# A change to a kernel

A Trainium2 kernel in raw Bass. Each change is traced through the code before it is run; then its result is given, and at the end why.

## The inputs

From the reference program:

~~~python
kernel_name = 'mk_macaron_d4_jaxref_r8_1ab274'
~~~

The reference program's inputs, by name, type and shape:

~~~text
L0_attn_x: float32 [1, 2048, 128]
L0_attn_w_qkv: float32 [128, 384]
L0_attn_w_out: float32 [128, 128]
L0_attn_pos_bias: float32 [44, 16]
L0_attn_scale_embed: float32 [44, 8]
L0_attn_if_gain: float32 [16]
L0_ffn_w_gate: float32 [352, 128]
L0_ffn_w_up: float32 [352, 128]
L0_ffn_w_down: float32 [128, 352]
L1_attn_wq: float32 [128, 128]
L1_attn_bq: float32 [128]
L1_attn_wk: float32 [128, 128]
L1_attn_bk: float32 [128]
L1_attn_wv: float32 [128, 128]
L1_attn_bv: float32 [128]
L1_attn_wo: float32 [128, 128]
L1_attn_bo: float32 [128]
L1_ffn_wqkv: float32 [2, 128, 1536]
L1_ffn_q_scale: float32 [2, 64]
L1_ffn_k_scale: float32 [2, 64]
L1_ffn_wo: float32 [2, 512, 128]
L1_ffn_ln_g: float32 [2, 128]
L1_ffn_ln_b: float32 [2, 128]
L1_ffn_w1: float32 [2, 128, 682]
L1_ffn_b1: float32 [2, 682]
L1_ffn_w2: float32 [2, 341, 128]
L1_ffn_b2: float32 [2, 128]
L2_attn_Wq: float32 [128, 128]
L2_attn_bq: float32 [128]
L2_attn_Wk: float32 [128, 128]
L2_attn_bk: float32 [128]
L2_attn_Wv: float32 [128, 128]
L2_attn_bv: float32 [128]
L2_attn_Wo: float32 [128, 128]
L2_attn_bo: float32 [128]
L2_ffn_w_router: float32 [8, 128]
L2_ffn_w1: float32 [128, 2048]
L2_ffn_w2: float32 [2048, 128]
L3_attn_Wq: float32 [128, 128]
L3_attn_bq: float32 [128]
L3_attn_Wk: float32 [128, 128]
L3_attn_bk: float32 [128]
L3_attn_Wv: float32 [128, 128]
L3_attn_bv: float32 [128]
L3_attn_Wp: float32 [128, 128]
L3_attn_bp: float32 [128]
L3_attn_rel_bias_table: float32 [32, 16]
L3_ffn_Wr: float32 [128, 8]
L3_ffn_br: float32 [8]
L3_ffn_W1: float32 [8, 128, 512]
L3_ffn_b1: float32 [8, 512]
L3_ffn_W2: float32 [8, 512, 128]
L3_ffn_b2: float32 [8, 128]
~~~

## The kernel

This version passes the check below. Parts that the changes do not touch are left out, as marked.

~~~python
from contextlib import ExitStack
import numpy as np
import concourse.bass as bass
from concourse import mybir
ALU = mybir.AluOpType
ACT = mybir.ActivationFunctionType
AXX = mybir.AxisListType.X
F32 = mybir.dt.float32
BF16 = mybir.dt.bfloat16
I32 = mybir.dt.int32
N = 2048
NT = 16
OFFS = list(range(41)) + [128, 48, 192]
NJ = len(OFFS)
# ... lines 15 to 19 left out
def const_arrays():
# ... lines 21 to 47 left out
    sc = np.power(base[None, :], power[:, None]).astype(f)
# ... lines 49 to 78 left out
class Queue:
    def __init__(self, sem):
        self.sem, self.count, self.items, self.waited = sem, 0, [], {}
    def wait(self, *tokens):
        for t in tokens:
# ... lines 84 to 87 left out
            elif self.waited.get(t[0].num, 0) < t[1]:
                self.waited[t[0].num] = t[1]
                self.items.append(lambda e, t=t: e.wait_ge(t[0], t[1]))
    def do(self, fn, *tokens):
        self.wait(*tokens)
        self.count += 1
        self.items.append(lambda e: fn(e).then_inc(self.sem, 1))
        return (self.sem, self.count)
    def now(self):
        return (self.sem, self.count) if self.count else None
    def tt(self, o, a, b, op, *w):
        return self.do(lambda e: e.tensor_tensor(o, a, b, op), *w)
    def ts(self, o, a, s1, s2, op0, op1, *w):
        if op1 is None:
            return self.do(lambda e: e.tensor_scalar(o, a, s1, None, op0), *w)
        return self.do(lambda e: e.tensor_scalar(o, a, s1, s2, op0, op1), *w)
    def stt(self, o, a, s, b, op0, op1, *w):
        return self.do(lambda e: e.scalar_tensor_tensor(o, a, s, b, op0, op1), *w)
# ... lines 106 to 109 left out
    def act(self, o, a, f, *w, bias=0.0, scale=1.0, acc=None):
        return self.do(lambda e: e.activation(o, a, f, bias=bias, scale=scale, accum_out=acc), *w)
# ... lines 112 to 115 left out
    def mm(self, parts, *w):
        def fn(e):
            for o, l, r, a, z in parts:
                last = e.matmul(o, l, r, start=a, stop=z, skip_group_check=True)
            return last
        return self.do(fn, *w)
    def tr(self, parts, ident, *w):
        def fn(e):
            for o, a in parts:
                k = a.shape[0]
                last = e.transpose(o, a, ident[0:k, 0:k])
            return last
        return self.do(fn, *w)
class DmaSem:
    def __init__(self, sem):
        self.sem, self.count = sem, 0
    def load(self, q, o, a, *w):
        q.wait(*w)
        self.count += 16
        q.items.append(lambda e: e.dma_start(o, a).then_inc(self.sem, 16))
        return (self.sem, self.count)
class Arena:
    def __init__(self, t, size):
        self.t, self.size, self.at = t, size, 0
    def f32(self, *shape, parts=128):
        n = int(np.prod(shape))
        a = self.t[0:parts, self.at:self.at + n]
        self.at += n + (n & 1)
        assert self.at <= self.size, ("arena", self.at, self.size)
        return shaped(a, shape)
    def bf16(self, *shape, parts=128):
        n = int(np.prod(shape))
        m = (n + 1) // 2
        a = self.t[0:parts, self.at:self.at + m].bitcast(BF16)
        self.at += m + (m & 1)
        assert self.at <= self.size, ("arena", self.at, self.size)
# ... lines 152 to 158 left out
def bc(a, shape, *at):
    for x in at:
        a = a.unsqueeze(x)
    return a.broadcast_to(list(shape))
class Prog:
    pass
def build(nc, I, out, scr):
    ctx = ExitStack()
    with ctx:
        def sb(name, n):
            return ctx.enter_context(nc.sbuf_tensor(name, [128, n], F32))
        def sem(name):
            return ctx.enter_context(nc.semaphore(name))
        g = Prog()
        g.I, g.scr = I, scr
        g.X = shaped(sb("X", 2048)[:, :], (NT, 128))
        g.XN = shaped(sb("XN", 2048)[:, :], (NT, 128))
        g.XT = sb("XT", 2052)
        g.C = sb("C", 128 * 4 + 16 + 128)
        g.identb = ctx.enter_context(nc.sbuf_tensor("identb", [128, 128], BF16))
        g.st = shaped(sb("st", 96)[:, :], (NT, 6))
        g.mv = shaped(sb("mv", 32)[:, :], (NT, 2))
        g.rs = sb("rs", 16)
        g.half = sb("halves", 16)
        g.wr = Arena(sb("WR", 4200), 4200)
        g.ar = Arena(sb("AR", 41500), 41500)
        ps = ctx.enter_context(nc.psum_tensor("ps", [128, 4096], F32))
        g.ps = ps
        g.bank = [ps[:, 512 * b:512 * b + 512] for b in range(8)]
# ... lines 188 to 193 stand in the diff
        g.d_x, g.d_c, g.d_w, g.d_out, g.d_scr, g.d_w2 = (
            DmaSem(sem(n)) for n in ("d_x", "d_c", "d_w", "d_out", "d_scr", "d_w2"))
        g.d_st = [DmaSem(sem("d_st%d" % i)) for i in range(2)]
        g.d_ms = [DmaSem(sem("d_ms%d" % i)) for i in range(4)]
        g.d_ps = [DmaSem(sem("d_ps%d" % i)) for i in range(4)]
        g.d_h, g.d_r, g.d_b = (DmaSem(sem(n)) for n in ("d_h", "d_r", "d_b"))
        g.t_x = g.d_x.load(S, g.X, I["L0_attn_x"])
        g.t_c = g.d_c.load(S, g.C[:, :], I["c_mats"])
        g.ident, g.anti, g.shift, g.carry = (g.C[:, 128 * i:128 * i + 128] for i in range(4))
        g.blk = g.C[:, 512:528]
        g.blk8 = g.C[:, 528:656]
        g.t_half = V.fill(g.half[:, :], -0.5)
        P.wait(g.t_c)
        stages = [l0_ffn, l0_attn, l0_ffn, l1_ffn, l1_attn, l1_ffn,
                  l2_ffn, l2_attn, l2_ffn, l3_ffn, l3_attn, l3_ffn]
        for k, stage in enumerate(stages):
# ... lines 210 to 215 stand in the diff
        @block.vector
        def _(e):
            for f in V.items:
                f(e)
        @block.scalar
        def _(e):
            for f in A.items:
                f(e)
        @block.gpsimd
        def _(e):
            for f in G.items:
                f(e)
        @block.tensor
        def _(e):
            for f in P.items:
                f(e)
        @block.sync
        def _(e):
# ... lines 234 to 239 stand in the diff
        q.wait(*tokens)
    g.free = [None] * 8
def statistics(g, src, c, *w):
    V, G = g.V, g.G
    ts = [V.do(lambda e, k=k: e.bn_stats(g.st[:, 4 * c + k, :], src[k]), *w) for k in range(4)]
    for k in range(4):
        t = V.do(lambda e, k=k: e.bn_aggr(g.mv[:, 4 * c + k, :], g.st[:, 4 * c + k, :]), ts[k])
    cols = slice(4 * c, 4 * c + 4)
    t = V.ts(g.rs[:, cols], g.mv[:, cols, 1], 1e-5, None, ALU.add, None, t)
    return G.tt(g.rs[:, cols], g.rs[:, cols], g.half[:, cols], ALU.pow, t, g.t_half)
def center(g, src, dst, c, t):
    return [g.V.ts(dst[k], src[k], g.mv[:, 4 * c + k, 0:1], g.rs[:, 4 * c + k:4 * c + k + 1], ALU.subtract, ALU.mult, t)
            for k in range(4)]
def settled(g, c, *w):
    if g.last:
# ... lines 255 to 261 left out
def centred(g):
    while g.waiting:
        c, x, t = g.waiting.pop(0)
# ... lines 265 to 281 left out
def turn(g, src, dst, ready, scale=None, bias=None, shifted=False, banks=(0, 1)):
    A, V, P = g.A, g.V, g.P
    out = []
    for c in range(4):
# ... lines 286 to 288 left out
        cols = slice(512 * c, 512 * c + 512)
        if shifted:
            a = A.act(dst[0:64, cols], g.bank[b][0:64, :], ACT.Copy, t)
# ... lines 292 to 301 left out
def quant_scale(g, src, ng, m, *w):
    V = g.V
# ... lines 304 to 306 left out
    ts = V.ts(s, s, -(2.0 ** 22) / 6.0, -(2.0 ** 22) * 1e-12, ALU.mult, ALU.min, t)
# ... lines 308 to 310 left out
    V = g.V
# ... lines 312 to 318 left out
    return g.A.act(m[2], m[0], ACT.Copy, t, scale=2.0 ** 22)
def l0_ffn(g):
    V, A, G, P, S = g.V, g.A, g.G, g.P, g.S
    ar = g.ar
    tn = None
    if not g.l0_ready:
        g.l0_ready = True
        g.wr.at = 0
        g.wgu = g.wr.f32(704)
        g.wdt = g.wr.f32(3, 128)
        W = ar.f32(1120)
        wq = W[:, 0:768].rearrange("p (a b) -> p a b", a=6)
# ... lines 331 to 340 left out
        t, ts = quant_scale(g, w3, 70, m, t)
# ... lines 342 to 353 left out
    HT = ar.f32(2, 4, 3, 128)
# ... lines 355 to 358 left out
    tT = [None] * 4
# ... lines 360 to 364 left out
    def scale_x(c):
        t, ts = quant_scale(g, x4(c), 32, mx[c % 2], tn[4 * c:4 * c + 4])
# ... lines 367 to 371 left out
        g.free[b] = tT[c] = A.act(g.XT[:, 512 * c:512 * c + 512], g.bank[b], ACT.Copy, t)
    def up(c, k):
# ... lines 374 to 376 left out
        tg = P.mm([(g.bank[b][:, 0:352], lt, g.wgu[:, 0:352], True, True)], g.free[b], tT[c])
        tu = P.mm([(g.bank[b + 1][:, 0:352], lt, g.wgu[:, 352:704], True, True)], g.free[b + 1])
        g.free[b] = A.act(SG[:, i % 2, :], g.bank[b][:, 0:352], ACT.Silu, tg, sgfree[i % 2])
# ... lines 380 to 391 left out
        g.free[b] = ty[c, k] = A.act(HT[0:96, c % 2, k, 2, :], g.bank[b][0:96, 256:384], ACT.Copy, t)
# ... lines 393 to 400 left out
    def round_h(c, ready, pieces):
        a, b, cc, s, r = mh
        ci = cc.bitcast(I32)
        t, ts = ready
# ... lines 405 to 423 left out
    th = gate(*u[1])
    round_x(3, r[3])
    for c in range(4):
        t, ts = quant_scale(g, h3[c % 3], 88, mh, th)
# ... lines 428 to 441 left out
        if c < 3:
            u = [up(c + 1, k) for k in (2, 3)]
            gate(*u[0])
            th = gate(*u[1])
# ... lines 446 to 451 left out
def l0_attn(g):
    V, A, G, P, S = g.V, g.A, g.G, g.P, g.S
    ar = g.ar
    I = g.I
    W = ar.f32(512)
# ... lines 457 to 462 left out
    W2 = ar.f32(NJ, 32)
# ... lines 464 to 484 left out
    tw = g.d_w.load(S, sel32, I["c_sel"])
# ... lines 486 to 489 left out
    tT = turn(g, g.XN, g.XT, tn)
# ... lines 491 to 505 left out
    g.free[2] = g.free[3] = [g.free[2], g.free[3]]
# ... lines 507 to 540 left out
    def soft_steps(c):
        flat = "p a b -> p (a b)"
        tkn = {}
        def lift(k):
            v = g.ps[:, 1024:1024 + 704]
            parts = [(v[:, 128 * gr:min(704, 128 * gr + 128)],
# ... lines 547 to 630 left out
    order = sorted((a + (b - a) * (i + 0.5) / len(x), k, i) for k, (x, a, b) in enumerate(lists) for i in range(len(x)))
    for _, k, i in order:
        lists[k][0][i]()
class Steps:
# ... lines 635 to 637 left out
        self.all, self.by, self.token, self.bank = [], {}, {}, {}
        self.left = {b: [] for b in self.banks}
    def add(self, key, q, us, rank, emit, after, opens=0, closes=None, table=None):
# ... lines 641 to 644 left out
    def order(self):
        todo = sorted(self.all, key=lambda s: s["rank"])
        done, free, table = {}, {}, {}
        idle, held = {b: 0.0 for b in self.banks}, {}
        out = []
        while todo:
            best = None
            for s in todo:
# ... lines 653 to 663 left out
                if best is None or t < best[0] - 1e-9:
                    best = (t, s, b)
            t, s, b = best
            todo.remove(s)
# ... lines 668 to 684 left out
        self.length = max(done.values())
        return out
    def emit(self):
        pending = {b: self.g.free[b] for b in self.banks}
        users = {}
        for _, s in self.order():
# ... lines 691 to 699 left out
def l1_ffn(g):
    V, A, G, P, S = g.V, g.A, g.G, g.P, g.S
    ar = g.ar
    I = g.I
    tn = normalize(g, g.X, g.XN)
    band = ar.bf16(2, 128)
    b32 = ar.f32(2, 128)
    tband = V.copy(band, b32, g.d_b.load(S, b32, I["c_band"]))
    XF = g.XN
    wts = []
# ... lines 710 to 720 stand in the diff
        if l:
            d.load(S, w["WQ"], I["L1_ffn_wqkv"][l])
        d.load(S, w["WO"], I["L1_ffn_wo"][l].rearrange("(a p) n -> p a n", p=128))
        d.load(S, w["W1"], I["L1_ffn_w1"][l])
        d.load(S, w["W2"][:, 0:2, :], I["L1_ffn_w2"][l][0:256, :].rearrange("(a p) n -> p a n", p=128))
        d.load(S, w["W2"][0:85, 2, :], I["L1_ffn_w2"][l][256:341, :])
        d.load(S, w["B1"], I["h_b1"][l])
        d.load(S, w["LG"], I["h_ln"][l])
        return d.load(S, w["B2"], I["h_b2"][l])
    KTA = ar.f32(4, 64 + 2048)
    RQ = ar.f32(4, 256)
    QK = ar.f32(3, 1024)
# ... lines 733 to 746 left out
    HT = ar.f32(2, 3, 512)
    XH = ar.f32(2, 512)
    vsem = g.d_ps + g.d_st
    tz = [V.fill(g.XT[64:128, 0:1], 0.0), G.fill(KTA[:, :, 0:64], 0.0),
# ... lines 751 to 753 left out
    tok, bank = st.token, st.bank
    tok["zero"], tok["band"] = tz, tband
    for k in range(NT):
        tok["in", k] = tn[k]
    tok["wq", 0], tok["qs"] = twq, tqs
    given = list(tok)
    st.add(("w", 0), "dma", 6.0, -130, lambda w: load_weights(0), [])
    st.add(("w", 1), "dma", 8.0, 300, lambda w: load_weights(1), [("proj", 0, 3, 2)])
    st.add(("wq", 1), "none", 0.0, 300, lambda w: w, [("w", 1)])
    def tile(l, i):
        return 16 * l + i
    def chunk_in(l, c):
        w4 = [("in", 4 * c + k) for k in range(4)] if l == 0 else [("final", 0, c)]
        own, over = (slice(512 * c, 512 * c + 512), slice(512 * c + 1, 512 * c + 513))
# ... lines 768 to 773 left out
        st.add(("own", l, c), "act", 0.6, rank,
               lambda w: A.act(g.XT[0:64, own], g.bank[bank["turn", l, c]][0:64, :], ACT.Copy, w),
# ... lines 776 to 788 left out
    def project(l, i):
# ... lines 790 to 798 left out
        def mm(j):
            def f(w):
                return P.mm([(g.bank[bank["proj", l, i, j]], x, wts[l]["WQ"][:, 512 * j:512 * j + 512], True, True)], w)
            st.add(("proj", l, i, j), "pe", 0.87, rank + j, f, need, opens=2 if j < 2 else 1)
# ... lines 803 to 868 left out
    def attend(l, i):
# ... lines 870 to 872 left out
        def scores(w):
            parts = []
# ... lines 875 to 896 left out
        def exps(k):
            def f(w):
                for s in range(4 * k, 4 * k + 4):
                    h = 2 * (s % 4) + s // 4
                    t = A.act(PB[:, n % 3, s, :], s8[:, s, :], ACT.Exp, w, scale=rn[:, n % 4, h:h + 1],
                              bias=nb[:, n % 2, s:s + 1], acc=rs[:, n % 3, s:s + 1])
# ... lines 903 to 928 left out
        def values(w):
            b = bank["values", l, i]
            parts = []
            for a in range(4):
                for half in range(2):
                    for odd in range(2):
                        h = 2 * a + odd
                        v = (VB, VS)[half][:, n % 6, 64 * h:64 * h + 64]
                        o = g.bank[b][64 * odd:64 * odd + 64, 128 * a + 64 * half:128 * a + 64 * half + 64]
                        parts.append((o, v, PT[:, n % 2, 4 * odd + a, 64 * half:64 * half + 64], True, True))
            return P.mm(parts, w)
# ... lines 940 to 951 left out
    def feed(l, c):
# ... lines 953 to 963 left out
        def shift(w):
            o = g.bank[bank["shift", l, c]][:, 0:256].rearrange("p (a b) -> p a b", b=64)
            parts = [(o, g.shift, own[:, :, 64:128], True, False),
# ... lines 967 to 977 left out
        cols = slice(4 * c, 4 * c + 4)
        def stats(w):
            ts = [V.do(lambda e, k=k: e.bn_stats(g.st[:, 4 * c + k, :], h2[:, k, :]), w) for k in range(4)]
# ... lines 981 to 988 left out
        def th(w):
# ... lines 990 to 993 left out
        st.add(("xh", l, c), "act", 0.75, rank + 3,
               lambda w: A.act(rh, g.bank[bank["th", l, c]], ACT.Identity, w, scale=wts[l]["LG"][:, 0:1],
                               bias=wts[l]["LG"][:, 1:2]),
# ... lines 997 to 1005 left out
        def gelu(k):
            r = size(k)
            st.add(("gelu%d" % k, l, c), "act", 0.65, rank + 4,
                   lambda w: A.act(GS[0:r, k, :], g.bank[bank["gate%d" % k, l, c]][0:r, :], ACT.Gelu, w,
                                   bias=wts[l]["B1"][0:r, 3 + k:4 + k]),
# ... lines 1011 to 1028 left out
        def down(w):
            parts = []
# ... lines 1031 to 1060 left out
def attn8(g, pre, names, scale, causal):
    V, A, G, P, S = g.V, g.A, g.G, g.P, g.S
    ar = g.ar
    I = g.I
    W = ar.f32(6 if causal else 4, 128)
    bqk = ar.f32(4 if causal else 2)
    bvb = ar.f32(2, 128)
    MK = ar.f32(4)
    trot = []
    def load_rotation(c):
        cols = slice(512 * c, 512 * c + 512)
        trot.append((g.d_r, g.d_h, g.d_b, g.d_scr)[c].load(S, ROT[:, :, cols], I["c_rot8"][:, :, cols]))
    if causal:
        g.wr.at = 0
# ... lines 1075 to 1080 left out
    tw = g.d_w.load(S, bvb, I[pre + "bvo"])
# ... lines 1082 to 1084 left out
    slots = 2 if causal else 4
    RC = ar.f32(2, 2048)
    REP = ar.f32(4, 128)
    QK = ar.f32(2, slots, 2048)
    MQK = ar.bf16(2, slots, 2048)
    HI = ar.bf16(3, 512)
    RAW = ar.f32(3, 512)
    VF = ar.f32(NT * 144 + 24)
    VV = VF[:, 0:NT * 144].rearrange("p (a b c) -> p a b c", a=NT, b=16)
    AO = g.XN
# ... lines 1095 to 1099 left out
    if causal:
# ... lines 1101 to 1108 left out
    assert not causal or ar.at <= 41500 - 9216
# ... lines 1110 to 1114 left out
    tov = [G.fill(VV[:, :, :, 8:9], 1.0), G.fill(VF[:, NT * 144:NT * 144 + 24], 0.0)]
    tn = normalize(g, g.X, g.XN)
    tT = turn(g, g.XN, g.XT, tn)
    trc = {}
    def compact(c, k):
        b, b2 = 2 * k, 2 * k + 1
        cols = slice(512 * c, 512 * c + 512)
        t = P.mm([(g.bank[b], W[:, k, :], g.XT[:, cols], True, True)], g.free[b], tT[c], tw)
        if not causal:
            g.free[b] = trc[c, k] = A.act(RC[:, k, cols], g.bank[b], ACT.Identity, t, bias=bqk[:, k:k + 1])
            return
        t2 = P.mm([(g.bank[b2], W[:, 4 + k, :], g.XT[:, cols], True, True)], g.free[b2])
        g.free[b] = t = V.stt(RC[:, k, cols], g.bank[b], bqk[:, k:k + 1], ROT[:, 0, cols], ALU.add, ALU.mult, t, trot[c])
        g.free[b2] = t2 = V.stt(F2[:, k, :], g.bank[b2], bqk[:, 2 + k:3 + k], ROT[:, 1, cols], ALU.add, ALU.mult,
                                   t2, f2f[k])
        trc[c, k] = f2f[k] = G.tt(RC[:, k, cols], RC[:, k, cols], F2[:, k, :], ALU.add, t, t2)
    tsp = {}
    hif = [None] * 3
    nhi = [0]
    background, later = [], []
    in_head, nsp = [False], [0]
    skf = [None] * slots
    def spread(gr, c, k, b):
        s, x = gr % slots, nhi[0] % 3
        nhi[0] += 1
# ... lines 1140 to 1155 stand in the diff
    tvv = {}
    def project_v(i):
        if in_head[0] and not causal:
            nsp[0] += 1
        b = nsp[0] % 4 if in_head[0] and not causal else spare()
        t = P.mm([(g.bank[b][:, 0:128], g.XT[:, 128 * i:128 * i + 128], W[:, 2, :], True, True)], g.free[b], tT[i // 4])
        tvv[i] = g.free[b] = V.tt(VV[:, i, :, 0:8], g.bank[b][:, 0:128].rearrange("p (h d) -> p h d", h=16),
                                  bvb[:, 0, :].rearrange("p (h d) -> p h d", h=16), ALU.add, t, tw, tov)
# ... lines 1164 to 1170 left out
    def flush():
        while later:
            spread_low(*later.pop(0))
    def need(table, key):
        while key not in table:
            if later:
                flush()
            else:
                background.pop(0)()
    O = 4
    stages = [(gr, qc) for gr in range(4) for qc in ((0, 1, 2, 3) if (gr % 2 == 0) == causal else (3, 2, 1, 0))]
    last_kt = [4 * qc + 3 if causal else NT - 1 for gr, qc in stages]
    mxf, mnf, otf = ([None] * 2 for _ in range(3))
    pbf = [None] * 4
    tm, te, tot, tmx = {}, {}, {}, {}
    ring = [0]
# ... lines 1187 to 1190 left out
    def keys_of(n, st):
        return 128 * (4 * stages[n][1] + st + 1) if causal else N
    def low(n, kt):
        return max(0, 128 * (kt - 4 * stages[n][1])) if causal else 0
    def max_pair(n, half, st, kc):
        gr, qc = stages[n]
        s, i = gr % slots, 4 * qc + st
        w = min(512, keys_of(n, st) - 512 * kc)
        near = causal and 128 * (i + 1) > 512 * kc and 512 * kc + w > 128 * (i - 1)
# ... lines 1200 to 1202 left out
        for h in (2 * half, 2 * half + 1):
            b = spare()
            t = P.mm([(g.bank[b][:, 0:w], MQK[32 * h:32 * h + 32, 0, s, 128 * i:128 * i + 128],
                       MQK[32 * h:32 * h + 32, 1, s, 512 * kc:512 * kc + w], True, True)],
                     g.free[b], tsp[gr, qc, 0], tsp[gr, kc, 1])
            o = 384 + 512 * kc - 128 * (i - 1)
            bias = BN[:, 4 * gr + h, o:o + w] if near else None
            out.append((n, h, st, kc, w, b, bias, t))
        return out
    def max_reduce(units):
        for n, h, st, kc, w, b, bias, t in units:
# ... lines 1214 to 1229 left out
        g.free[b] = tm[n] = V.tt(x, x, g.bank[b], ALU.add, mnf[q], tsp[gr, qc, 0])
    def score_pair(n, kt, u):
        gr, qc = stages[n]
        s, lo, b = gr % slots, low(n, kt), 2 * u
        parts = []
        for k in range(2):
            h = 2 * u + k
            parts.append((g.bank[b + k][:, lo:512], QK[32 * h:32 * h + 32, 1, s, 128 * kt:128 * kt + 128],
                          QK[32 * h:32 * h + 32, 0, s, 512 * qc + lo:512 * qc + 512], True, True))
        return P.mm(parts, g.free[b], g.free[b + 1], tm[n], tsp[gr, kt // 4, 1])
    def near_cols(n, kt):
        qc = stages[n][1]
        a, z = max(128 * kt, 512 * qc), min(128 * kt + 256, 512 * qc + 512)
        return (a, z) if causal and z > a else None
    def bias_by_adding(n, kt, t):
        gr, qc = stages[n]
# ... lines 1246 to 1248 left out
    def exp_near(n, kt, t):
        gr, qc = stages[n]
# ... lines 1251 to 1257 left out
        tc = A.act(nb, src[:, :, lo:hi], ACT.Copy, t, nbf[y])
        free = [tc]
        tp = G.tt(nb, nb, BF[:, 4 * gr:4 * gr + 2, a - 128 * kt:z - 128 * kt], ALU.add, tc, thb)
        if hi < 512:
            free.append(A.act(dst[:, :, hi:512], src[:, :, hi:512], ACT.Exp, t, pbf[x], scale=scale))
        g.free[0] = g.free[1] = free
        def last():
            te[n, kt, 0] = nbf[y] = A.act(dst[:, :, lo:hi], nb, ACT.Exp, tp, pbf[x], scale=scale)
        return last
    def exp_pair(n, kt, u, t):
# ... lines 1268 to 1270 left out
        te[n, kt, u] = g.free[b] = g.free[b + 1] = A.act(dst, src, ACT.Exp, t, pbf[x], thb, scale=scale)
    def value_step(n, kt):
        gr, lo = stages[n][0], low(n, kt)
        x = 2 * kt % 4
        need(tvv, kt)
        parts = [(g.bank[O][32 * h:32 * h + 32, lo:512], VF[:, 144 * kt + 9 * (4 * gr + h):144 * kt + 9 * (4 * gr + h) + 32],
                  PB[:, x + h // 2, 512 * (h % 2) + lo:512 * (h % 2) + 512], kt == 0, kt == last_kt[n])
                 for h in range(4)]
        t = P.mm(parts, te[n, kt, 0], te[n, kt, 1], g.free[O] if kt == 0 else None, tvv[kt], tov)
        pbf[x] = pbf[x + 1] = t
        if kt == last_kt[n]:
            q = n % 2
            if n % 4 == 3:
                skf[gr % slots] = t
            g.free[O] = tot[n] = A.act(OT[:, q, :], g.bank[O], ACT.Copy, t, otf[q])
    def finish(n):
        gr, qc = stages[n]
        q, b = n % 2, spare()
        t = P.tr([(g.bank[b][:, 128 * k:128 * k + 128], OT[:, q, 128 * k:128 * k + 128]) for k in range(4)],
                 g.ident, tot[n], g.free[b])
        otf[q] = t
        v = g.bank[b].rearrange("p (i h d) -> p i h d", i=4, h=4)
# ... lines 1293 to 1298 stand in the diff
        area = [0.15 + 0.85 * x + (0.35 if near_cols(n, kt) else 0.0) for (n, kt), x in zip(steps, area)]
    begin, at = {}, 0.0
    for (n, kt), a in zip(steps, area):
        begin.setdefault(n, at)
        at += a
    units = [(n, st, kc) for n in range(16) for st in range(4) for kc in range((keys_of(n, st) + 511) // 512)]
    full, cum = {}, 0.0
    upto = []
# ... lines 1307 to 1311 left out
    rate = min(1.0, full[15] / begin[15]) if causal else 1.0
# ... lines 1313 to 1336 left out
    def step_products(n, kt, goal):
        pairs = [next_pairs(half, goal, 3) for half in (1, 0)]
        order = [p[i] for i in range(3) for p in pairs if i < len(p)]
        near = near_cols(n, kt)
        need(tsp, (stages[n][0], kt // 4, 1))
        if order:
            max_reduce(max_pair(*order.pop(0)))
        t0 = score_pair(n, kt, 0)
        t1 = score_pair(n, kt, 1)
        if near:
            t1 = bias_by_adding(n, kt, t1)
            last = exp_near(n, kt, t0)
# ... lines 1349 to 1351 left out
        if near:
            last()
# ... lines 1354 to 1356 left out
    g.free[O] = V.now()
# ... lines 1358 to 1366 left out
    if causal:
# ... lines 1368 to 1371 left out
    else:
        background.extend(spread_step(gr, c, k) for gr in range(1, slots) for c in range(4) for k in (1, 0))
        background.extend(value_rows(2 * i, 2 * i + 1) for i in range(NT // 2))
    goal = full[0] + 1e-6 if causal else target(0.0)
    while (background and not causal) or upto[min(done)] <= goal:
        for half in (1, 0):
# ... lines 1378 to 1383 left out
            if background:
                background.pop(0)()
        if rows_due:
            max_rows(rows_due.pop(0))
        closed()
    while rows_due:
        max_rows(rows_due.pop(0))
    in_head[0] = False
    p = 0.0
    for j, (n, kt) in enumerate(steps):
        step_products(n, kt, target(p + area[j]))
        flush()
        if rows_due:
            max_rows(rows_due.pop(0))
        closed()
        if fin_due:
            finish(fin_due.pop(0))
        elif background:
            background.pop(0)()
        if j >= 1:
            pn, pk = steps[j - 1]
            value_step(pn, pk)
            if pk == last_kt[pn]:
                fin_due.append(pn)
                if slots == 2 and pn % 4 == 3 and stages[pn][0] + 2 < 4:
                    up = (0, 1, 2, 3) if stages[pn][0] % 2 == 0 else (3, 2, 1, 0)
                    background.extend(spread_step(stages[pn][0] + 2, c, k) for c in up for k in (1, 0))
        p += area[j]
    value_step(*steps[-1])
    if fin_due:
        finish(fin_due.pop(0))
    finish(15)
    tao = [V.now()] * NT
    tb = G.tt(g.X, g.X, bc(bvb[:, 1, :], [128, NT, 128], 1), ALU.add, tw, tn)
    tT = turn(g, AO, g.XT, tao)
    for c in range(4):
        b = 2 + c % 2
        t = P.mm([(g.bank[b][:, 128 * k:128 * k + 128], g.XT[:, 512 * c + 128 * k:512 * c + 128 * k + 128], W[:, 3, :],
                   True, True) for k in range(4)], tT[c], g.free[b])
        xs = g.X[:, 4 * c:4 * c + 4, :].rearrange("p a b -> p (a b)")
        g.free[b] = V.tt(xs, g.bank[b], xs, ALU.add, t, tb)
        settled(g, c, g.free[b])
def l1_attn(g):
    attn8(g, "L1a_", ("wq", "wk", "wv", "wo"), 0.25, False)
def l3_attn(g):
    attn8(g, "L3a_", ("wq", "wk", "wv", "wo", "wqr", "wkr"), 8.0 ** -0.5, True)
def l2_attn(g):
# ... lines 1431 to 1445 stand in the diff
    KS = ar.f32(NT, 2, 128)
    R4 = ar.f32(2, 144)
    T1 = ar.f32(2, 144)
    T3 = ar.f32(2, 144)
    tn = normalize(g, g.X, g.XN)
    tT = turn(g, g.XN, g.XT, tn)
    to = G.fill(VO[:, :, 128:130], 1.0)
    tq = []
    for c in range(4):
        b = 2 + c % 2
        t = P.mm([(g.bank[b], W[:, 0, :], g.XT[:, 512 * c:512 * c + 512], True, True)], tT[c], g.free[b], tw)
        g.free[b] = A.act(QT[:, 512 * c:512 * c + 512], g.bank[b], ACT.Relu, t, bias=bq[:, 0:1])
# ... lines 1458 to 1460 left out
    for i in range(NT):
        b = 4 + i % 2
        t = P.mm([(g.bank[b][:, 0:256], g.XT[:, 128 * i:128 * i + 128],
                   W[:, 1:3, :].rearrange("p a b -> p (a b)"), True, True)], g.free[b], tT[i // 4])
        t1 = V.tt(KV[:, i % 2, 0:128], g.bank[b][:, 0:128], bb[:, 0, :], ALU.add, t, kvf[i % 2])
        t2 = V.tt(VO[:, i, 0:128], g.bank[b][:, 128:256], bb[:, 1, :], ALU.add)
        g.free[b] = t2
        for k in range(2):
            t = V.ts(KS[:, i, k, :], KV[:, i % 2, 0:128], 0.0, sc[:, i, k:k + 1], ALU.max, ALU.mult, t1)
        kvf[i % 2] = t
        tk += [t, t2]
    for k in range(2):
        t = P.mm([(g.bank[6 + k][:, 0:129], KS[:, i, k, :], VO[:, i, 0:129], i == 0, i == NT - 1) for i in range(NT)],
                 g.free[6 + k], tk, to)
        V.tt(R4[:, k, 0:128], g.bank[6 + k][:, 0:128], g.blk8, ALU.mult, t)
        g.free[6 + k] = tr4 = V.ts(R4[:, k, 128:144], g.blk, g.bank[6 + k][:, 128:129], None, ALU.mult, None)
    tf = [None, None]
    tao = []
    for i in range(NT):
        b = 2 + i % 2
        q = i % 2
        t = P.mm([(g.bank[b][:, 0:288], QT[:, 128 * i:128 * i + 128], R4.rearrange("p a b -> p (a b)"), True, True)],
                 g.free[b], tq, tr4)
        t = V.ts(T1[:, q, :], g.bank[b][:, 0:144], sc[:, i, 0:1], None, ALU.mult, None, t, tf[q])
        t = V.stt(T3[:, q, :], g.bank[b][:, 144:288], sc[:, i, 1:2], T1[:, q, :], ALU.mult, ALU.add, t)
        g.free[b] = t
        t = V.ts(T3[:, q, 128:144], T3[:, q, 128:144], 1e-4, None, ALU.max, None, t)
        t = V.recip(T3[:, q, 128:144], T3[:, q, 128:144], t)
        t = V.tt(g.XN[:, i, :].rearrange("p (h d) -> p h d", h=16), T3[:, q, 0:128].rearrange("p (h d) -> p h d", h=16),
                 bc(T3[:, q, 128:144], [128, 16, 8], 2), ALU.mult, t, tT)
        tf[q] = t
        tao.append(t)
    tb = G.tt(g.X, g.X, bc(bb[:, 2, :], [128, NT, 128], 1), ALU.add, tn, tw)
    g.P.wait(tk)
    tT = turn(g, g.XN, g.XT, tao)
    for c in range(4):
        b = 4 + c % 2
        t = P.mm([(g.bank[b][:, 128 * k:128 * k + 128], g.XT[:, 512 * c + 128 * k:512 * c + 128 * k + 128], W[:, 3, :],
                   True, True) for k in range(4)], tT[c], g.free[b])
        xs = g.X[:, 4 * c:4 * c + 4, :].rearrange("p a b -> p (a b)")
        g.free[b] = V.tt(xs, g.bank[b], xs, ALU.add, t, tb)
        settled(g, c, g.free[b])
def near_bias(g):
    V, A, G, P, S = g.V, g.A, g.G, g.P, g.S
    top = Arena(g.ar.t, 41500)
    top.at = 41500 - 9216 - 10240
# ... lines 1507 to 1509 left out
    BN = top.bf16(16, 640)
    g.wr.at = 0
    xn = g.wr.f32(1552)
    HR = g.wr.bf16(16, 256)
    antib = g.wr.bf16(128)
# ... lines 1515 to 1519 left out
    def rest():
        t0 = P.mm([(g.bank[6][0:16, 0:384], tab, hot[:, 0:384], True, True)], t, g.free[6])
        t1 = P.mm([(g.bank[7][0:16, 0:384], tab, hot[:, 384:768], True, True)], g.free[7])
        t0 = V.tt(neg[:, 0:384], neg[:, 0:384], g.bank[6][0:16, 0:384], ALU.add, t0)
        t1 = V.tt(neg[:, 384:768], neg[:, 384:768], g.bank[7][0:16, 0:384], ALU.add, t1)
        g.free[6], g.free[7] = t0, t1
        tn = g.d_scr.load(S, g.scr["bias"], neg, t0, t1)
        S.wait(tn)
        src = g.scr["bias"]
        def load_bias(v, t):
            for h in range(16):
                ap = bass.AP(src.tensor, src.offset + h * 768 + v * 384, [[1, 128], [1, 256]])
                tl = g.d_h.load(S, HB[:, h, :], ap, t)
# ... lines 1533 to 1541 left out
    def table_step(k, b):
        if k < 8:
            t = P.mm([(g.bank[b], antib, HR[:, 2 * k:2 * k + 2, :], True, True)], g.free[b], made)
            o = BN[:, 2 * k:2 * k + 2, 384:640]
        else:
            j = 2 * (k - 8)
            t = P.mm([(g.bank[b], antib, HP[:, m, j:j + 2, :], m == 0, m == 2) for m in range(3)], g.free[b], made)
            o = BF[:, j:j + 2, :]
        g.free[b] = A.act(o, g.bank[b].rearrange("p (a b) -> p a b", a=2), ACT.Copy, t)
        if k == 15:
            g.near_bias = BF, BN, [g.free[b]] + made
    return rest, table_step
def moe(g, nf, top2):
    V, A, G, P, S = g.V, g.A, g.G, g.P, g.S
# ... lines 1556 to 1567 stand in the diff
        B1 = ar.f32(8, nf)
        B2 = ar.f32(128, parts=8)
        GT = ar.f32(2048, parts=8)
        g.d_w.load(S, B1, I[pre + "b1"])
        tw = g.d_w.load(S, B2, I[pre + "b2"])
# ... lines 1573 to 1579 stand in the diff
    L = ar.f32(NT, 8)
    L2 = ar.f32(NT, 8)
    m = ar.f32(NT)
    BE = ar.f32(NT, 64)
    TM = ar.f32(NT, 64)
    tn = normalize(g, g.X, g.XN)
    hf, nup, txs = {}, [0], [None] * NT
    def ups(e, c, *w):
        th = []
# ... lines 1589 to 1596 stand in the diff
            elif m1 % 2 or e == 0:
                t = A.act(o, g.bank[b], ACT.Relu, t, hf.get((m1, c)), tw, bias=B1[:, e, m1:m1 + 1])
            else:
                t = V.ts(o, g.bank[b], B1[:, e, m1:m1 + 1], 0.0, ALU.add, ALU.max, t, hf.get((m1, c)))
            g.free[b] = t
            th.append(t)
        return e, c, th
    def turn_in(c):
        b = 4 + c % 2
        t = P.tr([(g.bank[b][:, 128 * k:128 * k + 128], g.XN[:, 4 * c + k, :]) for k in range(4)],
                 g.ident, g.free[b], tn[4 * c:4 * c + 4])
        g.free[b] = A.act(g.XT[:, 512 * c:512 * c + 512], g.bank[b], ACT.Copy, t)
# ... lines 1609 to 1615 stand in the diff
    t = logits()
    lg = g.bank[6][:, 0:128].rearrange("p (i e) -> p i e", e=8)
    if top2:
        t = V.copy(L, lg, t)
    else:
        t = V.tt(L, lg, bc(BR, [128, NT, 8], 1), ALU.add, t, tw)
    g.free[6] = t
    s8, s88 = [128, NT, 8], [128, NT, 8, 8]
# ... lines 1624 to 1632 left out
    last = t
    for i in range(NT):
        t = V.tt(be[:, i], pj[:, i], pe[:, i], ALU.is_gt, last)
        t2 = V.tt(tm[:, i], pj[:, i], pe[:, i], ALU.is_equal)
    t = V.tt(TM, TM, bc(LT[:, 0, :, :].rearrange("p a b -> p (a b)"), [128, NT, 64], 1), ALU.mult, t2, tw)
    t = V.tt(BE, BE, TM, ALU.add, t)
    tr = V.red(L2.rearrange("p i e -> p (i e)"), BE.rearrange("p i (e j) -> p (i e) j", e=8), ALU.add, t)
    if top2:
        t = V.stt(L2, L2, 1.5, L, ALU.is_lt, ALU.mult, tr)
        t = V.red(m, L2, ALU.add, t)
        t = V.recip(m, m, t)
        t = V.ts(m, m, 0.5, None, ALU.mult, None, t)
        tg = V.tt(L2, L2, bc(m, s8, 2), ALU.mult, t)
    else:
        t = V.tt(BE, BE, bc(LT[:, 1, :, :].rearrange("p a b -> p (a b)"), [128, NT, 64], 1), ALU.add, tr)
        for i in range(NT):
            t2 = V.tt(tm[:, i], be[:, i], pj[:, i], ALU.mult, t)
        t2 = V.red(BE[:, :, 0:8], TM.rearrange("p i (e j) -> p i e j", e=8), ALU.add, t2, t)
        t3 = V.ts(BE[:, :, 8:16], L2, 0.5, None, ALU.is_lt, None, t)
        t = V.ts(BE[:, :, 0:8], BE[:, :, 0:8], 0.8, None, ALU.is_lt, None, t2)
        t = V.tt(BE[:, :, 0:8], BE[:, :, 0:8], BE[:, :, 8:16], ALU.max, t, t3)
        t = V.tt(L2, BE[:, :, 0:8], L, ALU.mult, t)
        tg = V.ts(L2, L2, 0.5, None, ALU.mult, None, t)
    if bias_steps:
        bias_steps[0]()
    def gate_bias(c):
        b = 4 + c % 2
        t = P.tr([(g.bank[b][0:8, 128 * k:128 * k + 128], L2[:, 4 * c + k, :]) for k in range(4)], g.ident, tg, g.free[b])
        t = g.free[b] = A.act(GT[:, 512 * c:512 * c + 512], g.bank[b][0:8, :], ACT.Copy, t)
        return c, t
    def gate_add(c, t):
        b = 6 + c % 2
        t = P.mm([(g.bank[b][:, 128 * k:128 * k + 128], GT[:, 512 * c + 128 * k:512 * c + 128 * k + 128], B2,
                   True, True) for k in range(4)], t, tw, g.free[b])
        xs = g.X[:, 4 * c:4 * c + 4, :].rearrange("p a b -> p (a b)")
        g.free[b] = V.tt(xs, g.bank[b], xs, ALU.add, t, txs[4 * c:4 * c + 4])
        txs[4 * c:4 * c + 4] = [g.free[b]] * 4
    todo, gates = [first], []
    for e in range(8):
        for c in range(4):
# ... lines 1673 to 1687 stand in the diff
    for k in range(4):
# ... lines 1689 to 1695 stand in the diff
        i = 4 * c + k
        txs[i] = g.V.stt(g.X[:, i, :], g.bank[b][:, 128 * k:128 * k + 128], L2[:, i, e:e + 1], g.X[:, i, :],
                         ALU.mult, ALU.add, t, tg, txs[i])
    g.free[b] = txs[4 * c + 3]
    if e == 7:
        settled(g, c, txs[4 * c:4 * c + 4])
def l2_ffn(g):
    moe(g, 2, True)
def l3_ffn(g):
    moe(g, 4, False)
def lay_out(x):
# ... lines 1707 to 1709 left out
    o["L0_attn_x"] = np.ascontiguousarray(a["L0_attn_x"].reshape(NT, 128, 128).transpose(1, 0, 2))
    for k in ("L0_attn_w_qkv", "L0_attn_w_out", "L0_ffn_w_gate", "L0_ffn_w_up", "L0_ffn_w_down",
              "L1_ffn_wqkv", "L1_ffn_wo", "L1_ffn_w1", "L1_ffn_w2", "L3_attn_rel_bias_table"):
# ... lines 1713 to 1726 left out
    o["h_qs"] = np.ascontiguousarray(np.broadcast_to(
        np.stack([qs, sw(qs), ks, sw(ks)], 1)[:, None], (2, 128, 4, 64)))
    half8 = (np.arange(128) // 8) * 8 + (np.arange(128) + 4) % 8
    for pre, src, names, tr in (("L1a_", "L1_attn_", ("wq", "wk", "wv", "wo"), True),
                                ("L3a_", "L3_attn_", ("Wq", "Wk", "Wv", "Wp"), False),
                                ("L2a_", "L2_attn_", ("Wq", "Wk", "Wv", "Wo"), True)):
        for d, n in zip(("wq", "wk", "wv", "wo"), names):
            w = a[src + n]
            o[pre + d] = np.ascontiguousarray(w.T) if tr else w
            if src == "L3_attn_" and d in ("wq", "wk"):
                o[pre + d + "r"] = np.ascontiguousarray(w[:, half8])
        bo = a[src + ("bp" if src == "L3_attn_" else "bo")]
        if pre == "L2a_":
            o[pre + "bq"] = np.ascontiguousarray(np.stack([a[src + "bq"], a[src + "bq"]], 1))
            o[pre + "bb"] = rep(np.stack([a[src + "bk"], a[src + "bv"], bo], 0))
        else:
            b4 = [a[src + "bq"], a[src + "bk"]]
            if src == "L3_attn_":
                b4 += [v[half8] for v in b4]
            o[pre + "bqk"] = np.ascontiguousarray(np.stack(b4, 1))
            o[pre + "bvo"] = rep(np.stack([a[src + "bv"], bo], 0))
# ... lines 1748 to 1758 left out
def program(nc, arrays):
    named, I = {}, {}
    for name, v in arrays.items():
        named["in_" + name] = v
        I[name] = nc.dram_tensor("in_" + name, v.shape, mybir.dt.from_np(v.dtype), kind="ExternalInput").ap()
    out = nc.dram_tensor("out_0", (128, NT, 128), F32, kind="ExternalOutput").ap()
    scr = {"parts": nc.dram_tensor("scr_parts", (2, 3, 128, 2048), BF16, kind="Internal").ap(),
           "bias": nc.dram_tensor("scr_bias", (16, 768), F32, kind="Internal").ap()}
# ... lines 1767 to 1776 left out
~~~

## The check

Each version is built for the chip and then run in the instruction-level simulator with its race detector on. The run must end, and the outputs must be finite and agree with the reference within bounds. A version can fail by a data race, a semaphore race, a deadlock, NaN or inf, wrong values, a read of memory that it has not written, or a refusal by the build. The simulator fills memory that was never written with NaN and refuses most reads of bytes that still belong to an earlier tile.

## Change 1, to the kernel above

~~~diff
--- before.py
+++ after.py
@@ -188,6 +188,9 @@
         g.free = [None] * 8
         g.early, g.waiting, g.out, g.last = {}, [], out, False
         g.near_bias = None
+        g.t_turn = None
+        g.d_two = [DmaSem(sem("d_ah%d" % i)) for i in range(2)]
+        g.d_ah = g.d_two[0]
         V, A, G, P, S = (Queue(sem(n)) for n in ("s_dve", "s_act", "s_pool", "s_pe", "s_sp"))
         g.V, g.A, g.G, g.P, g.S = V, A, G, P, S
         g.l0_ready = False
@@ -210,6 +213,8 @@
             g.ar.at = 0
             g.last = k == len(stages) - 1
             stage(g)
+            if not g.last:
+                fetch_ahead(g, stages[k + 1])
             barrier(g)
         S.wait((g.d_out.sem, g.d_out.count), *[(d.sem, d.count) for d in [g.d_scr] + g.d_ps])
         block = ctx.enter_context(nc.Block())
@@ -234,6 +239,28 @@
             for f in S.items:
                 f(e)
         assert max(q.count for q in (V, A, G, P, S)) < 60000
+def fetch_ahead(g, stage):
+    S, I, wr = g.S, g.I, g.wr
+    g.d_ah = g.d_two[(g.d_ah is g.d_two[0]) * 1]
+    if stage is l1_ffn:
+        wr.at = 2152
+        g.wq0, g.qs0 = wr.f32(1536), [wr.f32(4, 64) for _ in range(2)]
+        for l in range(2):
+            g.t_ahead = g.d_ah.load(S, g.qs0[l], I["h_qs"][l])
+        g.t_ahead = g.d_ah.load(S, g.wq0, I["L1_ffn_wqkv"][0])
+    elif stage in (l2_ffn, l3_ffn):
+        wr.at, n, pre = (1714, 256, "L2f_") if stage is l2_ffn else (3664, 512, "L3f_")
+        g.w10, g.wrt = wr.f32(n), wr.f32(8)
+        g.d_ah.load(S, g.w10, I[pre + "w1"][:, 0, :], g.t_turn)
+        g.t_ahead = g.d_ah.load(S, g.wrt, I[pre + "wr"])
+    elif stage is l2_attn:
+        wr.at = 2152
+        g.l2w = wr.f32(4, 128), wr.f32(2), wr.f32(3, 128), wr.f32(NT, 2)
+        for k, n in enumerate(("wq", "wk", "wv", "wo")):
+            g.d_ah.load(S, g.l2w[0][:, k, :], I["L2a_" + n])
+        g.d_ah.load(S, g.l2w[1], I["L2a_bq"])
+        g.d_ah.load(S, g.l2w[2], I["L2a_bb"])
+        g.t_ahead = g.d_ah.load(S, g.l2w[3], I["c_sc"])
 def barrier(g):
     tokens = [q.now() for q in (g.V, g.A, g.G, g.P)]
     for q in (g.V, g.A, g.G, g.P, g.S):
@@ -710,11 +737,10 @@
     g.wr.at = 0
     for l in range(2):
         m = g.wr if l == 0 else ar
-        wts.append(dict(WQ=m.f32(1536), WO=m.f32(4, 128), W1=m.f32(682), W2=m.f32(3, 128), B1=m.f32(6), LG=m.f32(2),
-                        B2=m.f32(128), QS=m.f32(4, 64)))
-    for l, w in enumerate(wts):
-        tqs = g.d_h.load(S, w["QS"], I["h_qs"][l])
-    twq = g.d_r.load(S, wts[0]["WQ"], I["L1_ffn_wqkv"][0])
+        wts.append(dict(WQ=ar.f32(1536) if l else g.wq0, WO=m.f32(4, 128), W1=m.f32(682), W2=m.f32(3, 128), B1=m.f32(6), LG=m.f32(2),
+                        B2=m.f32(128), QS=g.qs0[l]))
+    assert g.wr.at <= 1714
+    twq = tqs = g.t_ahead
     tqs = [V.ts(w["QS"][:, 0:2, :], w["QS"][:, 0:2, :], 8.0, None, ALU.mult, None, tqs) for w in wts][-1]
     def load_weights(l):
         w, d = wts[l], g.d_w if l else g.d_w2
@@ -1140,16 +1166,20 @@
         cols = slice(512 * c, 512 * c + 512)
         t = P.mm([(g.bank[b], REP[:, gr, :], RC[:, k, cols], True, True)], g.free[b], trc[c, k], trep)
         traw = g.free[b] = A.act(RAW[:, x, :], g.bank[b], ACT.Copy, t, hif[x])
-        thi = A.act(HI[:, x, :], RAW[:, x, :], ACT.Copy, traw, tw, scale=MK[:, 1 + k:2 + k])
+        thi = A.act(HI[:, x, :], RAW[:, x, :], ACT.Copy, traw, tw, scale=1.0 if causal else MK[:, 1 + k:2 + k])
         tqk = None
-        if not k:
+        if causal:
+            tqk = G.ts(QK[:, k, s, cols], RAW[:, x, :], MK[:, 0:1], MK[:, 3:4] if k else None, ALU.mult,
+                       ALU.add if k else None, traw, tw, skf[s])
+        elif not k:
             tqk = A.act(QK[:, 0, s, cols], RAW[:, x, :], ACT.Copy, traw, tw, skf[s], scale=MK[:, 0:1])
-        elif causal:
-            tqk = A.act(QK[:, 1, s, cols], RAW[:, x, :], ACT.Identity, traw, tw, skf[s], scale=MK[:, 0:1], bias=MK[:, 3:4])
         return gr, c, k, x, traw, thi, tqk
     def spread_low(gr, c, k, x, traw, thi, tqk):
         s, cols = gr % slots, slice(512 * c, 512 * c + 512)
-        t = G.tt(MQK[:, k, s, cols], HI[:, x, :], RAW[:, x, :], ALU.add, thi)
+        if causal:
+            t = V.stt(MQK[:, k, s, cols], HI[:, x, :], MK[:, 1 + k:2 + k], RAW[:, x, :], ALU.mult, ALU.add, thi, tw)
+        else:
+            t = G.tt(MQK[:, k, s, cols], HI[:, x, :], RAW[:, x, :], ALU.add, thi)
         if tqk is None:
             tqk = V.ts(QK[:, 1, s, cols], RAW[:, x, :], MK[:, 0:1], MK[:, 3:4], ALU.mult, ALU.add, traw, tw, skf[s])
         hif[x] = tsp[gr, c, k] = [t, tqk]
@@ -1293,6 +1323,7 @@
         t = V.recip(RD[:, q, :, :], v[:, :, :, 8], t)
         g.free[b] = V.tt(AO[:, 4 * qc:4 * qc + 4, 32 * gr:32 * gr + 32].rearrange("p i (h d) -> p i h d", h=4),
                          v[:, :, :, 0:8], bc(RD[:, q, :, :], [128, 4, 4, 8], 3), ALU.mult, t)
+    g.t_turn = list(trc.values()) if causal else None
     steps = [(n, kt) for n in range(16) for kt in range(last_kt[n] + 1)]
     area = [(512 - low(n, kt)) / 512.0 for n, kt in steps]
     if causal:
@@ -1431,15 +1462,8 @@
     V, A, G, P, S = g.V, g.A, g.G, g.P, g.S
     ar = g.ar
     I = g.I
-    W = ar.f32(4, 128)
-    bq = ar.f32(2)
-    bb = ar.f32(3, 128)
-    sc = ar.f32(NT, 2)
-    for k, n in enumerate(("wq", "wk", "wv", "wo")):
-        g.d_w.load(S, W[:, k, :], I["L2a_" + n])
-    g.d_w.load(S, bq, I["L2a_bq"])
-    g.d_w.load(S, bb, I["L2a_bb"])
-    tw = g.d_w.load(S, sc, I["c_sc"])
+    W, bq, bb, sc = g.l2w
+    tw = g.t_ahead
     QT = ar.f32(2048)
     KV = ar.f32(2, 256)
     VO = ar.f32(NT, 130)
@@ -1556,12 +1580,13 @@
     ar = g.ar
     I = g.I
     pre = "L2f_" if top2 else "L3f_"
-    W1 = ar.f32(8, nf * 128)
+    W1 = ar.f32(7, nf * 128)
+    W1 = [g.w10] + [W1[:, e, :] for e in range(7)]
     W2 = ar.f32(8, nf, 128)
-    WR = ar.f32(8)
+    WR = g.wrt
+    tah = g.t_ahead
     BR = ar.f32(8)
     LT = ar.f32(2, 8, 8)
-    g.d_w.load(S, WR, I[pre + "wr"])
     g.d_w.load(S, BR, I[pre + "br"]) if not top2 else None
     tw = g.d_w.load(S, LT, I["c_lt"])
     if not top2:
@@ -1573,7 +1598,8 @@
     tex = []
     for e in range(8):
         d = (g.d_ms + g.d_ps)[e]
-        d.load(S, W1[:, e, :], I[pre + "w1"][:, e, :])
+        if e:
+            d.load(S, W1[e], I[pre + "w1"][:, e, :])
         tex.append(d.load(S, W2[:, e, :, :], I[pre + "w2"][:, e, :, :]))
     bias_steps = [] if top2 or g.near_bias else near_bias(g)
     HT = ar.f32(nf, 2048)
@@ -1589,8 +1615,8 @@
         for m1 in range(nf):
             b = nup[0] % 4
             nup[0] += 1
-            t = P.mm([(g.bank[b], W1[:, e, 128 * m1:128 * m1 + 128], g.XT[:, 512 * c:512 * c + 512], True, True)],
-                     g.free[b], tex[e], *w)
+            t = P.mm([(g.bank[b], W1[e][:, 128 * m1:128 * m1 + 128], g.XT[:, 512 * c:512 * c + 512], True, True)],
+                     g.free[b], tex[e] if e else tah, *w)
             o = HT[:, m1, 512 * c:512 * c + 512]
             if top2:
                 t = A.act(o, g.bank[b], ACT.Gelu, t, hf.get((m1, c)))
@@ -1609,7 +1635,7 @@
         return g.free[b]
     def logits():
         return P.mm([(g.bank[6][:, 8 * i:8 * i + 8], g.XT[:, 128 * i:128 * i + 128], WR, True, True) for i in range(NT)],
-                    tT, tw, g.free[6])
+                    tT, tah, g.free[6])
     tT = [turn_in(0), turn_in(1)]
     first = ups(0, 0, tT[0])
     tT += [turn_in(2), turn_in(3)]
@@ -1673,15 +1699,15 @@
             if e or c:
                 todo.append(ups(e, c))
             if len(todo) > 1:
-                moe_down(g, todo.pop(0), HT, W2, L2, nf, hf, tg, txs)
+                moe_down(g, todo.pop(0), HT, W2, L2, nf, hf, tg, txs, tex)
             if bias_steps and 3 <= e < 7:
                 bias_steps[1](4 * e + c - 12, 4 + (4 * e + c + 2) % 4)
             if e == 2 and not top2:
                 gates.append(gate_bias(c))
             if e == 3 and not top2:
                 gate_add(*gates.pop(0))
-    moe_down(g, todo.pop(0), HT, W2, L2, nf, hf, tg, txs)
-def moe_down(g, what, HT, W2, L2, nf, hf, tg, txs):
+    moe_down(g, todo.pop(0), HT, W2, L2, nf, hf, tg, txs, tex)
+def moe_down(g, what, HT, W2, L2, nf, hf, tg, txs, tex):
     e, c, th = what
     b = 4 + (4 * e + c) % 4
     parts = []
@@ -1689,7 +1715,7 @@
         for m1 in range(nf):
             parts.append((g.bank[b][:, 128 * k:128 * k + 128], HT[:, m1, 512 * c + 128 * k:512 * c + 128 * k + 128],
                           W2[:, e, m1, :], m1 == 0, m1 == nf - 1))
-    t = g.P.mm(parts, th, g.free[b])
+    t = g.P.mm(parts, th, g.free[b], tex[e])
     for m1 in range(nf):
         hf[(m1, c)] = t
     for k in range(4):
~~~

### Trace

1. Hunks in order.
 - `build`: adds `g.t_turn`, two semaphores `d_two` and the pointer `g.d_ah`.
 - Stage loop: calls `fetch_ahead(g, stages[k + 1])` after each stage and before its barrier.
 - `fetch_ahead`: toggles `d_ah`; loads next-stage weights into the arena `wr` (4200 words).
 - `l1_ffn`: takes WQ of layer 0 and both QS from `wr`, and waits on `g.t_ahead`.
 - `spread`/`spread_low`: causal QK moves to Pool; causal MQK moves to Vector `stt`, with HI unscaled.
 - `attn8`: after `finish`, sets `g.t_turn = list(trc.values()) if causal else None`.
 - `l2_attn`: W, bq, bb, sc come from `g.l2w`.
 - `moe`: expert 0's W1 and WR come from `wr`; `W1` becomes a list; `moe_down` gains a wait on `tex[e]`.

2. Semaphores first. The toggle runs at every stage: after stages 0, 1, 2 it selects d_two[1], [0], [1]. The `l1_ffn` fetches after stages 2 and 4 both use [1], the `l2_ffn` fetch after 5 uses [0], `l2_attn` after 6 [1], `l2_ffn` after 7 [0], and `l3_ffn` after 8 and 10 [1]. Can a consumer pass on a partial count? Each consumer waits on the last token, the total of all loads on that semaphore: 48 after the first `l1_ffn` fetch, 96 after the second. The Trainium skill says only the full count means all data has landed. Reuse occurs after the consuming stage and its barrier, so this holds.

3. Does the first fetch collide with `l0_ffn`? That stage holds `wgu` 704 plus `wdt` 384, words 0..1088. The fetch takes 2152..3688 for `wq0` and 3688..4200 for two QS of 256 words. It fits exactly, and `assert self.at <= self.size` accepts 4200.

4. `l1_ffn` allocates 512+682+384+6+2+128 = 1714 words, equal to `assert g.wr.at <= 1714`. The removed loads on `d_h` and `d_r` took their waits along; `twq = tqs = g.t_ahead` replaces both. QS is scaled in place by 8, but the second `l1_ffn` gets a fresh load issued during `l1_attn`, after the first stage's barrier. The printed `wr` reset in `attn8` is inside `if causal:`, so no printed use in `l1_attn` collides.

5. The next targets are 1714..1978 for `l2_ffn` (256+8), against `l1_ffn` at 0..1714 and 2152..4200: disjoint. For `l2_attn`, 512+2+384+32 = 930 words at 2152..3082, against 1714..1978: disjoint. Returning to `l2_ffn` at 1714..1978 is also clear.

6. The `l3_ffn` fetch takes 3664..4176 and 4176..4184. Its stage calls `near_bias`, which resets `wr.at` and allocates 1552 + 2048 + 64 = 3664 words in the printed lines. The areas abut without overlap. Lines 1515 to 1519 are left out, so any further `wr` allocation there is unseen.

7. Expert 0: `ups` waits on `tah`, which covers both W1 and WR, and `logits` waits on `tah`. W2 of expert 0 formerly came with `tex[0]` through `ups`; now `moe_down` passes `tex[e]`. That gap is closed by `t = g.P.mm(parts, th, g.free[b], tex[e])`.

8. New causal operands: Pool reads RAW and MK in SBUF and writes QK, touching no PSUM. Vector reads HI, MK and RAW in SBUF and writes MQK in bf16. With `k = 0`, `op1` is None and `ts` takes its one-operation branch. Could RAW or HI be refilled too early? `hif[x] = tsp[gr, c, k] = [t, tqk]` carries both readers, and `traw` waits on `hif[x]`. QK's old readers are waited for through `skf[s]`.

9. Remaining: the fetch for the final `l3_ffn`, issued while `l3_attn` runs, at 3664..4184. `l3_attn` resets `g.wr.at = 0` in its causal branch. ROT is indexed `ROT[:, 0, cols]` and `ROT[:, 1, cols]` with columns to 2048, that is 2 x 2048 = 4096 words. Its allocation is in lines left out (1075 to 1080); directly after the `wr` reset, and at a size that fits 4200, it is evidently in `wr` at 0..4096. The fetch then overwrites words 3664..4096, which are ROT[:, 1, 1616:2048], in chunk c = 3.

10. What protects them? Only `g.d_ah.load(S, g.w10, ..., g.t_turn)`. Each `trc[c, k]` is a Pool add waiting for both Vector reads of ROT, so all eight tokens would suffice. But are they in the dictionary when copied? `trc = {}` is filled only by running `compact`; defining it does nothing. The copy sits after the definition of `finish`, before `steps = [...]`. The call of `compact` is not printed. Between its definition and the copy, the printed text is nested definitions and plain tables, with short gaps at 1164 to 1170 and 1187 to 1190 that must also hold the definitions of `value_rows`, `spread_step` and `spare`. The head begins later, near `g.free[O] = V.now()` and lines 1358 to 1366, where the first-group spreading and thus the projections naturally stand.

11. If so, the list is empty at copy time. `list(...)` is a snapshot, so later entries of `trc` never reach it. The sync queue then issues the `w10` load right behind the rotation loads with no wait. Does queue order help? The Trainium skill says two DMAs through the same engine are not ordered, and only the completion semaphore orders them. So the `w10` write is unordered both with the ROT chunk 3 load and with Vector's reads of ROT. The barrier comes after the fetch on the sync queue and cannot help.

12. Weighing: the other address ranges and waits close. The riskiest access is the `w10` load over the tail of ROT, guarded only by a list apparently copied before it is filled. The race detector would meet it on any schedule; wrong values would be only a later consequence. Two facts rest on unseen lines, namely the place of the `compact` calls and of ROT. The forecast is a data race; if `compact` runs before the copy, a pass is expected.

Verdict before the run: it fails with a data race (chance of passing: 32 in 100).

### Result

The version failed with a data race.

~~~text
RaceCondition: Single-core race (core 0)
WRITE(WR) without proper synchronization with prior op WRITE(WR) that updates d_scr to 32, but this WRITE only waited on d_scr >= 16. Both are SDMA packets (numbered per (queue, engine) ring, over the whole run, in the order their producers registered them): prior is packets on HWDGE queue of SP (qSPDynamicHW) engines 0,1,2,3,4,5,6,7,8,9,10,11,12,13,14,15 (#361 on engine 0); current is packets on HWDGE queue of SP (qSPDynamicHW) engines 0,1,2,3,4,5,6,7,8,9,10,11,12,13,14,15 (#362 on engine 0): same ring (engine 0), but no packet from #361 up to (not including) #362 carries DMB or WB, and a bit [cut]
Prior Instruction I-36400 :  SP DMACopy out=[dt.float32@WR_set+1536:[[4200, 128], [2048, 2], [1, 512]]] in=[dt.float32@in_c_rot8_set+1536:[[2048, 256], [1, 1], [1, 512]]] queue=qSPDynamicHW mode=Copy oob_is_err=True cce_op=AluOpType.bypass single_packet=False ant_dge_precooked=False  update:S[d_scr]+=16
Current Instruction I-36401 :  SP DMACopy out=[dt.float32@WR_set+3664:[[4200, 128], [1, 512]]] in=[dt.float32@in_L3f_w1_set:[[4096, 128], [1, 512]]] queue=qSPDynamicHW mode=Copy oob_is_err=True cce_op=AluOpType.bypass single_packet=False ant_dge_precooked=True  update:S[d_ah1]+=16
~~~

## Trying a fix

Steps 9 to 11 found it: I-36400 fills ROT's third-chunk tail, words 3584 to 4095, and I-36401 writes 3664 to 4175 behind it; the message is cut after "and a bit". The likely empty `trc` copy must be taken after every `compact`, so behind `finish(15)`.

~~~diff
--- before.py
+++ after.py
@@ -1324,5 +1324,4 @@
         g.free[b] = V.tt(AO[:, 4 * qc:4 * qc + 4, 32 * gr:32 * gr + 32].rearrange("p i (h d) -> p i h d", h=4),
                          v[:, :, :, 0:8], bc(RD[:, q, :, :], [128, 4, 4, 8], 3), ALU.mult, t)
-    g.t_turn = list(trc.values()) if causal else None
     steps = [(n, kt) for n in range(16) for kt in range(last_kt[n] + 1)]
     area = [(512 - low(n, kt)) / 512.0 for n, kt in steps]
@@ -1445,4 +1444,5 @@
         finish(fin_due.pop(0))
     finish(15)
+    g.t_turn = list(trc.values()) if causal else None
     tao = [V.now()] * NT
     tb = G.tt(g.X, g.X, bc(bvb[:, 1, :], [128, NT, 128], 1), ALU.add, tw, tn)
~~~

The list now holds all eight Pool tokens. Each follows both Vector reads of its ROT chunk, and those follow the rotation load, so `w10` is ordered behind writer and readers; `wrt` follows on the same queue. No count or space changes. The main risk is what the stop hid: the causal `spread_low` on Vector, whose MQK readers are covered through the PE token behind `traw`, and left-out uses of `wr` above 4096. Chance of passing: 88 in 100.

The patched version passed the check.

The run confirms that the later snapshot removes this race; the patched version was not run on a chip. It cures the fault, keeps the prefetch, and gives up the unsafe overlap with ROT's use. "ROT's third-chunk tail" should read chunk `c = 3`, the fourth, of ROT's second plane; I-36400 also fills words 1536 to 2047, the same chunk of the first plane. "so behind `finish(15)`" is one safe place; any later than the last `compact` would do. The empty copy and "all eight Pool tokens" rest on left-out `compact` calls.

## Why change 1 failed

The completion semaphore decides the case. By the Trainium skill's DMA page, a later DMA's write is not ordered after an earlier DMA's write without a wait on it, even in one ring of one engine. Before the change, expert 0's `W1` lay in `ar` and was loaded inside `l3_ffn`, behind the barrier that ended `l3_attn`. A chip can be harmed: early weights could be read as rotation factors.

The trace in hindsight. The forecast was right, and steps 9 to 11 decided it. The message confirms the layout and the load pair of step 11. The place of the `compact` calls rested on left-out lines; the patched version supports the late filling, but whether the list was wholly empty stays unprinted. Step 11's "no wait" is not contradicted: the counted wait on d_scr may be an earlier one on that queue. Step 10's list of gaps is incomplete: lines 1214 to 1229 are also left out between the definition of `compact` and the copy, and they end `max_reduce` and begin another definition. Its "must also hold" is too strong as well, since a helper such as `value_rows` or `spread_step` may be defined after the copy, before its first call. Neither changes the forecast.

To carry over. When a prefetch into reused memory is guarded by tokens copied from a table, check that the copy stands after the code that fills the table; the DMA page gives no order between the writes of two loads on one queue without a completion wait.
